# Two residual graph layers, edge messages then aggregation, over 128 graphs

A Trainium2 kernel in raw Bass, and a series of changes to it. Each change is traced through the code, then its result is given.

Each engine but sync runs `step(b, u)` over the 128 graphs as a software pipeline: three lead steps, six unrolled graphs per trip of a hardware loop, and four tail steps. In a step the scalar engine seeds places of the three-deep PSUM `ring`, the tensor engine gathers neighbour terms into them with one-hot matrices, and the vector engine sums their positive parts into `acc`. Two further PSUM tensors of one bank each are shared: `prep` holds `pq_ps`, `out1_ps` and `out2_ps`, and `post` holds the transposes and the row codes. Gpsimd finishes the sums, the second normalisation and the bias. Only counted semaphores order the engines, and most waits compare a count with the graph number.

## The inputs

The reference program's inputs, by name, type and shape:

~~~text
x: float32 [128, 128, 64]
adj: float32 [128, 128, 128]
L0_gnn_W1: float32 [128, 192]
L0_gnn_b1: float32 [192]
L0_gnn_W2: float32 [192, 64]
L0_gnn_b2: float32 [64]
L1_gnn_W: float32 [64, 64]
~~~

## The kernel

This version passes the check below.

~~~python
from contextlib import ExitStack
import concourse.bass as bass
from concourse import mybir
F32 = mybir.dt.float32
F16 = mybir.dt.float16
I32 = mybir.dt.int32
ALU = mybir.AluOpType
ACT = mybir.ActivationFunctionType
AX_X = mybir.AxisListType.X
EPS = 1e-5
SLOTS = 4
BANKS = 2
PER_BANK = SLOTS // BANKS
RING = 3
REGULAR = 4
CHUNKS = REGULAR + 1
COVERED = REGULAR * SLOTS
PARTS = 8
GROUP = 2
QUAD = 4
HOT_RING = 6
BODY = 6
STORE = 4
def gnn_kernel(nc, x, adjT, W1a, W1b, b1, W2, b2, W3T, CONSTS, out):
    N, B, F = x.shape
    H = W1a.shape[1]
    O = W2.shape[1]
    H2 = H - N
    ROW = PER_BANK * H
    PER_PART = B // PARTS
    QUADS = PER_PART // QUAD
    GROUPS = PARTS // GROUP
    LOOPED = (N - COVERED) // SLOTS
    SHIFT = SLOTS.bit_length() - 1
    assert N == 128 and B == N and F == O and N < H <= 256 and ROW <= 512 and 2 * H + 2 * O <= 512 and 4 * N <= 512
    assert BODY % 2 == 0 and CHUNKS * BODY % RING == 0 and REGULAR * BODY // 2 % HOT_RING == 0 and HOT_RING == REGULAR + 2 and 1 << SHIFT == SLOTS and QUADS + 2 <= RING * BANKS
    with ExitStack() as ctx:
        def sb(name, shape, dt=F32):
            return ctx.enter_context(nc.sbuf_tensor(name, shape, dt))
        def sem(name):
            return ctx.enter_context(nc.semaphore(name))
        x_all = sb("x_all", [N, B, F])
        adj_all = sb("adj_all", [N, B, N])
        mask_all = sb("mask_all", [N, B, N], F16)
        code_kj = mask_all
        code_jk = sb("code_jk", [N, B, N], F16)
        w_pq = sb("w_pq", [F + 1, 2 * H])
        w2a = sb("w2a", [N, O])
        w2b = sb("w2b", [H2, O])
        w3t = sb("w3t", [F, O])
        b2_rows = sb("b2_rows", [N, O])
        consts = sb("consts", [N, 3, N])
        before, ident, count = consts[:, 0, :], consts[:, 1, :], consts[:, 2, :]
        loop_codes = sb("loop_codes", [N, SLOTS])
        to_scale = sb("to_scale", [N, 4])
        to_scale_i = to_scale[:, :].bitcast(I32)
        ones_row = sb("ones_row", [1, N])
        ident_h = sb("ident_h", [N, N], F16)
        count_h = sb("count_h", [N, N], F16)
        ones_h = sb("ones_h", [1, N], F16)
        count_off = sb("count_off", [1, N], F16)
        ones = sb("ones", [N, N])
        half_power = sb("half_power", [N, 1])
        rstd1 = sb("rstd1", [N, B])
        shift1 = sb("shift1", [N, B])
        deg = sb("deg", [N, B])
        any_loops = sb("any_loops", [1, 1], I32)
        loops = sb("loops", [1, 2, B], I32)
        first_row = sb("first_row", [N, B])
        end_row = sb("end_row", [N, B])
        first_code = sb("first_code", [N, B], F16)
        spare = sb("spare", [N, B])
        h1 = sb("h1", [N, 2, F])
        h1T = sb("h1T", [F + 1, N])
        P = sb("P", [N, 2, H])
        PQ = sb("PQ", [N, 2, 2, 2 * H], F16)
        onehot_space = sb("onehot_space", [N, HOT_RING, SLOTS, N])
        onehot = onehot_space[:, :, :, :].bitcast(F16).rearrange("p c s (g n) -> p c s g n", g=2)
        scratch = onehot_space[:, :, :, :].rearrange("p c s n -> p (c s n)")
        stats1 = scratch[:, 0:6 * B].rearrange("p (b k) -> p b k", k=6)
        mom = scratch[:, 6 * B:10 * B].rearrange("p (k b) -> p k b", b=B)
        rows = scratch[:, 10 * B:11 * B]
        fits = scratch[:, 11 * B:12 * B]
        too_many = scratch[:, 12 * B:13 * B]
        edges_i = scratch[:, 13 * B:14 * B].bitcast(I32)
        rows_i = scratch[:, 14 * B:15 * B].bitcast(I32)
        owned = scratch[:, 15 * B:16 * B]
        upto = scratch[:, 16 * B:17 * B]
        w1b = scratch[0:F, 19 * B:19 * B + H]
        coder = scratch[:, 21 * B:22 * B].bitcast(F16)[:, 0:N]
        onehot_row = sb("onehot_row", [N, SLOTS, N], F16)
        from_first = sb("from_first", [N, N], F16)
        owner = sb("owner", [N, 2, N], F16)
        ownerT = sb("ownerT", [N, 2, N])
        code_row = sb("code_row", [N, N], F16)
        start = sb("start", [N, ROW])
        acc = sb("acc", [N, 2, BANKS, ROW])
        relu_row = sb("relu_row", [N, BANKS, ROW])
        hmT = sb("hmT", [N, 2, N])
        bias = sb("bias", [N, F])
        stats2 = sb("stats2", [N, 6])
        mv = sb("mv", [N, 2, 2])
        ve2 = sb("ve2", [N, 1])
        neg2 = sb("neg2", [N, 1])
        rstd2 = sb("rstd2", [N, 2])
        shift2 = sb("shift2", [N, 2])
        h2 = sb("h2", [N, F])
        aggT = sb("aggT", [F, N])
        ring = ctx.enter_context(nc.psum_tensor("ring", [N, RING, BANKS, 512], F32))
        prep = ctx.enter_context(nc.psum_tensor("prep", [N, 512], F32))
        post = ctx.enter_context(nc.psum_tensor("post", [N, 512], F32))
        bank = [ring[:, k // BANKS, k % BANKS, :] for k in range(RING * BANKS)]
        tables = bank[-1].rearrange("p (k b) -> p k b", b=B)
        pq_ps, out1_ps, out2_ps = prep[:, 0:2 * H], prep[:, 2 * H:2 * H + O], prep[:, 2 * H + O:2 * H + 2 * O]
        hmT_ps = (post[:, 0:N], post[0:H2, N:2 * N])
        h1T_ps, aggT_ps = post[0:F, 2 * N:3 * N], post[0:F, 3 * N:4 * N]
        code_row_ps, ownerT_ps = post[:, 0:N], post[:, N:2 * N]
        consts_in = sem("consts_in")
        first_weights_in = sem("first_weights_in")
        weights_in = sem("weights_in")
        x_in = [sem(f"x_in{g}") for g in range(PARTS)]
        adj_in = [sem(f"adj_in{g}") for g in range(PARTS)]
        weights_ready = sem("weights_ready")
        mask_ready = sem("mask_ready")
        codes_summed = sem("codes_summed")
        code_kj_ready = sem("code_kj_ready")
        code_jk_ready = sem("code_jk_ready")
        late_codes_ready = sem("late_codes_ready")
        largest_ready = sem("largest_ready")
        largest_seen = sem("largest_seen")
        rows_counted = sem("rows_counted")
        fits_ready = sem("fits_ready")
        owned_ready = sem("owned_ready")
        owned_sums = sem("owned_sums")
        tables_ready = sem("tables_ready")
        ring_ready = sem("ring_ready")
        stats1_ready = sem("stats1_ready")
        moments_ready = sem("moments_ready")
        norm1_ready = sem("norm1_ready")
        dve_step = sem("dve_step")
        pool_step = sem("pool_step")
        h1_ready = sem("h1_ready")
        transposed = sem("transposed")
        mixed = sem("mixed")
        h1T_ready = sem("h1T_ready")
        p_ready = sem("p_ready")
        pq_ready = sem("pq_ready")
        p_part_ready = sem("p_part_ready")
        start_ready = sem("start_ready")
        onehot_ready = sem("onehot_ready")
        from_ready = sem("from_ready")
        owner_ready = sem("owner_ready")
        rows_summed = sem("rows_summed")
        rows_ready = sem("rows_ready")
        onehot_row_ready = sem("onehot_row_ready")
        seeded = sem("seeded")
        gathered = sem("gathered")
        summed = sem("summed")
        relu_row_ready = sem("relu_row_ready")
        onehot_loop_ready = sem("onehot_loop_ready")
        loop_codes_ready = sem("loop_codes_ready")
        loop_seeded = sem("loop_seeded")
        loop_gathered = sem("loop_gathered")
        loop_summed = sem("loop_summed")
        half_ready = sem("half_ready")
        hm_ready = sem("hm_ready")
        half_row_ready = sem("half_row_ready")
        hm_row_ready = sem("hm_row_ready")
        hmT_ready = sem("hmT_ready")
        bias_ready = sem("bias_ready")
        xb_ready = sem("xb_ready")
        x1_ready = sem("x1_ready")
        stats2_ready = sem("stats2_ready")
        mv_ready = sem("mv_ready")
        ve2_ready = sem("ve2_ready")
        rstd2_ready = sem("rstd2_ready")
        neg2_ready = sem("neg2_ready")
        norm2_ready = sem("norm2_ready")
        h2_ready = sem("h2_ready")
        aggT_ready = sem("aggT_ready")
        y_ready = sem("y_ready")
        stored = sem("stored")
        HEAD, TAIL = 3, 4
        LATE = PARTS - 2
        def lead(step, lo=-HEAD, hi=0):
            for b in range(lo, hi):
                step(b, b % BODY)
        def graphs(eng, step):
            for b in range(BODY):
                step(b, b)
            rounds = (B - HEAD) // BODY
            with eng.Fori(1, rounds) as t:
                for u in range(BODY):
                    step(t * BODY + u, u)
            for b in range(rounds * BODY, B + TAIL):
                step(b, b % BODY)
        def exists(b):
            return not isinstance(b, int) or 0 <= b < B
        def first_graph(b):
            return isinstance(b, int) and b == 0
        def place(u, i):
            return (CHUNKS * u + i) % RING
        def hot_place(pair, i):
            return (REGULAR * pair + i) % HOT_RING
        def load(eng, which, b):
            return eng.value_load(loops[0:1, which, bass.ds(b, 1)], min_val=0,
                                  max_val=LOOPED * (1 if which else B))
        def has_loops(eng):
            return eng.snap(eng.value_load(any_loops[0:1, 0:1], min_val=0, max_val=B))
        until = {}
        for eng in (nc.tensor, nc.scalar, nc.vector, nc.gpsimd):
            until[eng.engine] = eng.alloc_register("until")
        def wait_apart(eng, semaphore, value):
            if not isinstance(value, int):
                eng.reg_mov(until[eng.engine], value)
                eng.wait_ge(weights_ready, 1)
                value = until[eng.engine]
            eng.wait_ge(semaphore, value)
        block = ctx.enter_context(nc.Block())
        @block.sync
        def _(sp):
            sp.dma_start(consts[:, :, :], CONSTS).then_inc(consts_in, 16)
            for g in range(PARTS):
                b = slice(g * PER_PART, (g + 1) * PER_PART)
                sp.dma_start(adj_all[:, b, :], adjT[:, b, :]).then_inc(adj_in[g], 16)
                sp.dma_start(x_all[:, b, :], x[:, b, :]).then_inc(x_in[g], 16)
            with sp.Fori(0, B // STORE) as t:
                sp.wait_ge(y_ready, t * STORE + STORE)
                b = bass.ds(t * STORE, STORE)
                sp.dma_start(out[:, b, :], x_all[:, b, :]).then_inc(stored, 16)
            sp.wait_ge(stored, 16 * B // STORE)
        @block.tensor
        def _(pe):
            def codes(g):
                pe.wait_ge(mask_ready, g + 1)
                for q in range(QUADS):
                    quad = g * QUADS + q
                    later = not isinstance(g, int) or g > 0
                    if later:
                        pe.wait_ge(code_kj_ready, quad - QUADS + 1)
                    nc.tensor.matmul(bank[q], coder, mask_all[:, bass.ds(QUAD * quad, QUAD), :], start=True, stop=True)
                    if q >= 2 or later:
                        if isinstance(g, int) and quad - 2 >= LATE * QUADS:
                            pe.wait_ge(late_codes_ready, quad - 2 - LATE * QUADS + 1)
                        else:
                            pe.wait_ge(code_jk_ready, quad - 2 + 1)
                    for i in range(QUAD):
                        mask = mask_all[:, QUAD * quad + i, :]
                        last = nc.tensor.matmul(bank[QUADS + q % 2][:, i * N:(i + 1) * N], mask, coder, start=True, stop=True)
                    last.then_inc(codes_summed, 1)
            codes(0)
            pe.wait_ge(largest_ready, 1)
            nc.tensor.matmul(post[0:1, 0:F + 1], to_scale[0:F + 1, 0:1], ident[0:F + 1, 0:F + 1], start=True,
                             stop=True).then_inc(largest_seen, 1)
            pe.wait_ge(largest_ready, 2)
            nc.tensor.matmul(post[:, N:N + 1], ones_row[:, :], to_scale[0:1, 1:2], start=True, stop=True).then_inc(largest_seen, 1)
            with pe.Fori(1, LATE) as g:
                codes(g)
            pe.wait_ge(weights_ready, 2)
            def gather(to, parts, hot):
                for s in range(SLOTS):
                    dst = ring[:, to, s // PER_BANK, s % PER_BANK * H:(s % PER_BANK + 1) * H]
                    for part in range(2):
                        last = nc.tensor.matmul(dst, hot(s), parts[:, part, H:2 * H], start=False, stop=(part == 1),
                                                skip_group_check=True)
                return last
            some_loops = []
            def step(b, u):
                main = exists(b)
                parts = PQ[:, u % 2]
                for i in range(CHUNKS):
                    if main:
                        if i == 0:
                            pe.wait_ge(pq_ready, b + 1)
                        if i < REGULAR:
                            if u % 2 == 0:
                                pe.wait_ge(onehot_ready, b * (REGULAR // 2) + i + 1)
                            hot = lambda s: onehot[:, hot_place(u // 2, i), s, u % 2, :]
                            pe.wait_ge(seeded, b * REGULAR + i + 1)
                        else:
                            pe.wait_ge(p_part_ready, b + 1)
                            pe.wait_ge(summed, b * REGULAR + 2)
                            for bank_ in range(BANKS):
                                for part in range(2):
                                    nc.tensor.matmul(ring[:, place(u, i), bank_, 0:ROW].rearrange("p (s h) -> p s h", h=H),
                                                     owner[:, u % 2, :],
                                                     parts[:, part, 0:H].unsqueeze(1).broadcast_to([N, PER_BANK, H]),
                                                     start=(part == 0), stop=False, skip_group_check=True)
                            pe.wait_ge(onehot_row_ready, b + 1)
                            hot = lambda s: onehot_row[:, s, :]
                        gather(place(u, i), parts, hot).then_inc(gathered, 1)
                    if i == 0 and main:
                        pe.wait_ge(owner_ready, b + 1)
                        if exists(b - 4):
                            pe.wait_ge(aggT_ready, b - 3)
                        elif exists(b - 2):
                            pe.wait_ge(hmT_ready, b - 1)
                        else:
                            pe.wait_ge(h1T_ready, b + 2)
                        own = owner[:, u % 2, :]
                        nc.tensor.matmul(code_row_ps, code_jk[:, b, :], own, start=True, stop=False)
                        nc.tensor.matmul(code_row_ps, first_code[:, bass.ds(b, 1)].broadcast_to([N, N]), own, start=False, stop=False)
                        nc.tensor.matmul(code_row_ps, ones_h[:, :], count_off[:, :], start=False, stop=True)
                        nc.tensor.matmul(ownerT_ps, own, ident_h[:, :], start=True, stop=True).then_inc(rows_summed, 1)
                    if i == 1:
                        if exists(b - 5):
                            pe.wait_ge(y_ready, b - 4)
                        elif exists(b):
                            pe.wait_ge(pq_ready, b + 1)
                        if exists(b + 1):
                            pe.wait_ge(h1T_ready, b + 2)
                            last = nc.tensor.matmul(pq_ps, h1T[:, :], w_pq[:, :], start=True, stop=True)
                        if exists(b - 2):
                            pe.wait_ge(hmT_ready, b - 1)
                            nc.tensor.matmul(out1_ps, hmT[:, 0, :], w2a[:, :], start=True, stop=False)
                            last = nc.tensor.matmul(out1_ps, hmT[0:H2, 1, :], w2b[:, :], start=False, stop=True)
                        if exists(b - 4):
                            pe.wait_ge(aggT_ready, b - 3)
                            last = nc.tensor.matmul(out2_ps, aggT[:, :], w3t[:, :], start=True, stop=True)
                        if exists(b + 1) or exists(b - 2) or exists(b - 4):
                            last.then_inc(mixed, 1)
                    if i == 3:
                        if main:
                            pe.wait_ge(rows_ready, b + 1)
                        if exists(b + 2):
                            pe.wait_ge(h1_ready, b + 3)
                            last = nc.tensor.matmul(h1T_ps, h1[:, u % 2, :], ident, start=True, stop=True)
                        if exists(b - 1):
                            pe.wait_ge(hm_ready, b)
                            pe.wait_ge(hm_row_ready, b)
                            hm, hm_row = acc[:, (u + 1) % 2, 0, 0:H], relu_row[:, 0, 0:H]
                            for k, h in enumerate((slice(0, N), slice(N, H))):
                                nc.tensor.matmul(hmT_ps[k], hm[:, h], ident, start=True, stop=False)
                                last = nc.tensor.matmul(hmT_ps[k], hm_row[:, h], ownerT[:, (u + 1) % 2, :], start=False, stop=True)
                        if exists(b - 3):
                            pe.wait_ge(h2_ready, b - 2)
                            last = nc.tensor.matmul(aggT_ps, h2[:, :], adj_all[:, b - 3, :], start=True, stop=True)
                        if exists(b + 2) or exists(b - 1) or exists(b - 3):
                            last.then_inc(transposed, 1)
                if main:
                    if first_graph(b):
                        some_loops.append(has_loops(nc.tensor))
                    with nc.tensor.If(some_loops[0] > 0):
                        first, n = load(nc.tensor, 0, b), load(nc.tensor, 1, b)
                        with nc.tensor.If(n > 0):
                            with nc.tensor.Fori(0, n) as k:
                                pe.wait_ge(onehot_loop_ready, first + k + 1)
                                pe.wait_ge(loop_seeded, first + k + 1)
                                gather(place(u, CHUNKS), parts, lambda s: onehot_row[:, s, :]).then_inc(loop_gathered, 1)
            lead(step, hi=-1)
            codes(LATE)
            lead(step, lo=-1)
            codes(LATE + 1)
            pe.wait_ge(rows_counted, 1)
            nc.tensor.matmul(tables[:, 0, :], ones[:, :], rows, start=True, stop=True)
            nc.tensor.matmul(tables[:, 1, :], rows, ones[:, :], start=True, stop=True).then_inc(rows_summed, 1)
            pe.wait_ge(owned_ready, 1)
            nc.tensor.matmul(tables[:, 2, :], upto, owned, start=True, stop=True)
            nc.tensor.matmul(tables[:, 3, :], too_many, before, start=True, stop=True).then_inc(owned_sums, 1)
            pe.wait_ge(code_kj_ready, B // QUAD)
            pe.wait_ge(late_codes_ready, (PARTS - LATE) * QUADS)
            for k in range(RING * BANKS - 1):
                nc.tensor.matmul(bank[k], ident_h[:, :], code_jk[:, 0:QUAD, :], start=True, stop=True)
            pe.wait_ge(tables_ready, 1)
            nc.tensor.matmul(bank[-1], ident_h[:, :], code_jk[:, 0:QUAD, :], start=True, stop=True).then_inc(ring_ready, 1)
            graphs(nc.tensor, step)
        @block.scalar
        def _(act):
            with nc.allow_non_contiguous_dma("small weights"):
                for dst, src in ((w_pq[0:F, 0:H], W1a), (w1b, W1b), (w_pq[F:F + 1, 0:H], b1)):
                    act.dma_start(dst, src).then_inc(first_weights_in, 16)
                for dst, src in ((w2a[:, :], W2[0:N, :]), (w2b[:, :], W2[N:H, :]), (w3t[:, :], W3T),
                                 (b2_rows[:, :], b2.partition_broadcast(N))):
                    act.dma_start(dst, src).then_inc(weights_in, 16)
            def codes(g):
                for q in range(QUADS):
                    quad = g * QUADS + q
                    b = bass.ds(QUAD * quad, QUAD)
                    wait_apart(act, codes_summed, quad + 1)
                    nc.scalar.copy(code_kj[:, b, :], bank[q].rearrange("p (b j) -> p b j", b=QUAD)).then_inc(code_kj_ready, 1)
                    if not isinstance(g, int) or g < LATE:
                        nc.scalar.copy(code_jk[:, b, :], bank[QUADS + q % 2].rearrange("p (b k) -> p b k", b=QUAD)).then_inc(code_jk_ready, 1)
            codes(0)
            with nc.scalar.Fori(1, LATE) as g:
                codes(g)
            def seed(to, src):
                dst = ring[:, to, :, 0:ROW].rearrange("p a (s h) -> p a s h", h=H)
                return nc.scalar.copy(dst, src.unsqueeze(1).unsqueeze(1).broadcast_to([N, BANKS, PER_BANK, H]))
            def start_sums(b):
                nc.scalar.activation(start[:, 0:H], pq_ps[:, 0:H], ACT.Relu, scale=spare[:, bass.ds(b, 1)]).then_inc(start_ready, 1)
            some_loops = []
            def step(b, u):
                main = exists(b)
                for i in range(CHUNKS):
                    if main and i < REGULAR:
                        if i == 0:
                            act.wait_ge(p_ready, b + 1)
                        if i in (0, 1) and exists(b - 1):
                            act.wait_ge(summed, b * REGULAR - 1 + i)
                        if i == 2 and exists(b - 1):
                            act.wait_ge(relu_row_ready, b)
                        if i == 3:
                            act.wait_ge(summed, b * REGULAR + 1)
                        seed(place(u, i), P[:, u % 2, :]).then_inc(seeded, 1)
                    if i == 0 and exists(b + 1):
                        act.wait_ge(transposed, b + 2)
                        if main:
                            act.wait_ge(mixed, b + 1)
                        nc.scalar.copy(h1T[0:F, :], h1T_ps).then_inc(h1T_ready, 1)
                    if i == 0 and exists(b - 2):
                        act.wait_ge(transposed, b + 2)
                        if exists(b - 3):
                            act.wait_ge(mixed, b + 1)
                        nc.scalar.copy(hmT[:, 0, :], hmT_ps[0])
                        nc.scalar.copy(hmT[0:H2, 1, :], hmT_ps[1]).then_inc(hmT_ready, 1)
                    if i == 0 and exists(b - 4):
                        act.wait_ge(transposed, b + 2)
                        if exists(b - 5):
                            act.wait_ge(mixed, b + 1)
                        nc.scalar.copy(aggT[:, :], aggT_ps).then_inc(aggT_ready, 1)
                    if i == 1 and exists(b - 1):
                        act.wait_ge(gathered, b * CHUNKS)
                        if exists(b - 2):
                            act.wait_ge(transposed, b + 2)
                        nc.scalar.activation(relu_row[:, :, :], ring[:, place(u, -1), :, 0:ROW], ACT.Relu).then_inc(relu_row_ready, 1)
                    if i == 2 and main:
                        act.wait_ge(rows_summed, b + 2)
                        if exists(b - 1):
                            act.wait_ge(onehot_row_ready, b)
                        nc.scalar.copy(code_row[:, :], code_row_ps)
                        if exists(b - 2):
                            act.wait_ge(transposed, b + 2)
                        nc.scalar.copy(ownerT[:, u % 2, :], ownerT_ps).then_inc(rows_ready, 1)
                    if i == 3 and exists(b + 1):
                        act.wait_ge(mixed, b + 2)
                        if exists(b - 1):
                            act.wait_ge(gathered, b * CHUNKS)
                        nc.scalar.copy(PQ[:, (u + 1) % 2, 0, :], pq_ps)
                        nc.scalar.copy(P[:, (u + 1) % 2, :], pq_ps[:, 0:H]).then_inc(p_ready, 1)
                        if main:
                            start_sums(b + 1)
                    if i == 4 and exists(b - 3):
                        k = (u + 1) % 2
                        wait_apart(act, norm2_ready, b - 2)
                        if exists(b - 4):
                            act.wait_ge(transposed, b + 2)
                        nc.scalar.activation(h2[:, :], x_all[:, b - 3, :], ACT.Relu, bias=shift2[:, k:k + 1],
                                             scale=rstd2[:, k:k + 1]).then_inc(h2_ready, 1)
                    if i == 4 and exists(b + 3):
                        if exists(b + 1):
                            act.wait_ge(transposed, b + 2)
                        nc.scalar.activation(h1[:, (u + 1) % 2, :], x_all[:, b + 3, :], ACT.Relu, bias=shift1[:, bass.ds(b + 3, 1)],
                                             scale=rstd1[:, bass.ds(b + 3, 1)]).then_inc(h1_ready, 1)
                if main:
                    if first_graph(b):
                        some_loops.append(has_loops(nc.scalar))
                    with nc.scalar.If(some_loops[0] > 0):
                        first, n = load(nc.scalar, 0, b), load(nc.scalar, 1, b)
                        with nc.scalar.If(n > 0):
                            act.wait_ge(summed, b * REGULAR + 3)
                            with nc.scalar.Fori(0, n) as k:
                                wait_apart(act, loop_summed, first + k + 1)
                                seed(place(u, CHUNKS), P[:, u % 2, :]).then_inc(loop_seeded, 1)
                            wait_apart(act, loop_summed, first + n + 1)
                            act.reg_mov(until[act.engine], first + n)
            act.wait_ge(norm1_ready, 1)
            lead(step, hi=-1)
            codes(LATE)
            lead(step, lo=-1)
            codes(LATE + 1)
            act.wait_ge(norm1_ready, GROUPS)
            act.wait_ge(tables_ready, 1)
            act.wait_ge(pq_ready, 1)
            start_sums(0)
            act.wait_ge(ring_ready, 1)
            graphs(nc.scalar, step)
        @block.vector
        def _(dve):
            done = [0]
            def chain(ins):
                done[0] += 1
                ins.then_inc(dve_step, 1)
                dve.wait_ge(dve_step, done[0])
            nc.vector.memset(ones[:, :], 1.0)
            nc.vector.memset(ones_row[:, :], 1.0)
            nc.vector.memset(half_power[:, :], -0.5)
            nc.vector.memset(ones_h[:, :], 1.0)
            nc.vector.memset(start[:, :], 0.0)
            nc.vector.memset(h1T[F:F + 1, :], 1.0).then_inc(loop_summed, 1)
            nc.vector.memset(w_pq[F:F + 1, H:2 * H], 0.0)
            dve.wait_ge(consts_in, 16)
            nc.vector.tensor_tensor(upto, before, ident, ALU.add)
            nc.vector.scalar_tensor_tensor(coder, before, 2.0, ident, ALU.mult, ALU.add)
            nc.vector.tensor_scalar(count_h[:, :], count, 1.0, None, ALU.mult)
            nc.vector.tensor_scalar(count_off[:, :], count[0:1, :], -2.0 * SLOTS, None, ALU.mult)
            nc.vector.tensor_scalar(ident_h[:, :], ident, 1.0, None, ALU.mult).then_inc(weights_ready, 1)
            def mask(g):
                b = slice(g * PER_PART, (g + 1) * PER_PART)
                dve.wait_ge(adj_in[g], 16)
                nc.vector.tensor_scalar(mask_all[:, b, :], adj_all[:, b, :], 0.0, None, ALU.is_gt).then_inc(mask_ready, 1)
            def scale():
                dve.wait_ge(first_weights_in, 16 * 3)
                nc.vector.tensor_scalar(w_pq[0:F, H:2 * H], w1b, -1.0, None, ALU.mult)
                chain(nc.vector.tensor_tensor(w_pq[0:F, 0:H], w_pq[0:F, 0:H], w1b, ALU.add))
                nc.vector.tensor_reduce(to_scale[0:F + 1, 0:1], w_pq[:, :], AX_X, ALU.max, apply_absolute_value=True).then_inc(largest_ready, 1)
                dve.wait_ge(largest_seen, 1)
                nc.vector.tensor_reduce(to_scale[0:1, 1:2], post[0:1, 0:F + 1], AX_X, ALU.max).then_inc(largest_ready, 1)
                dve.wait_ge(largest_seen, 2)
                chain(nc.vector.tensor_copy(to_scale[:, 2:3], post[:, N:N + 1]))
                exponent = 1 << 23
                chain(nc.vector.tensor_scalar(to_scale_i[:, 3:4], to_scale_i[:, 2:3], 255 * exponent, None, ALU.bitwise_and))
                chain(nc.vector.tensor_scalar(to_scale_i[:, 3:4], to_scale_i[:, 3:4], float((127 - 100) * exponent), None, ALU.max))
                nc.vector.tensor_scalar(to_scale_i[:, 2:3], to_scale_i[:, 3:4], -1.0, float((2 * 127 + 8) * exponent), ALU.mult, ALU.add)
                chain(nc.vector.tensor_scalar(to_scale_i[:, 3:4], to_scale_i[:, 3:4], float(-8 * exponent), None, ALU.add))
                nc.vector.tensor_scalar(w_pq[:, :], w_pq[:, :], to_scale[0:F + 1, 2:3], None, ALU.mult).then_inc(weights_ready, 1)
            def late_codes(g):
                for q in range(QUADS):
                    b = slice((g * QUADS + q) * QUAD, (g * QUADS + q + 1) * QUAD)
                    dve.wait_ge(codes_summed, g * QUADS + q + 1)
                    nc.vector.tensor_copy(code_jk[:, b, :], bank[QUADS + q % 2].rearrange("p (b k) -> p b k", b=QUAD)).then_inc(late_codes_ready, 1)
            def second_part(b, u):
                nc.vector.tensor_tensor(PQ[:, u % 2, 1, H:2 * H], pq_ps[:, H:2 * H], PQ[:, u % 2, 0, H:2 * H],
                                        ALU.subtract).then_inc(pq_ready, 1)
            m_even, m_odd, s_even, s_odd = (stats1[:, :, k] for k in (1, 4, 2, 5))
            for g in range(PARTS):
                mask(g)
                if g == 0:
                    scale()
                if g > LATE:
                    late_codes(g - 1)
                dve.wait_ge(x_in[g], 16)
                for b in range(g * PER_PART, (g + 1) * PER_PART):
                    last = nc.vector.bn_stats(stats1[:, b, :], x_all[:, b, :])
                if g % GROUP < GROUP - 1:
                    continue
                last.then_inc(stats1_ready, 1)
                dve.wait_ge(stats1_ready, g // GROUP + 1)
                b = slice((g - GROUP + 1) * PER_PART, (g + 1) * PER_PART)
                nc.vector.tensor_tensor(mom[:, 0, b], m_even[:, b], m_odd[:, b], ALU.add)
                nc.vector.tensor_tensor(mom[:, 1, b], m_even[:, b], m_odd[:, b], ALU.subtract)
                chain(nc.vector.tensor_tensor(mom[:, 2, b], s_even[:, b], s_odd[:, b], ALU.add))
                nc.vector.tensor_scalar(mom[:, 0, b], mom[:, 0, b], -0.5, None, ALU.mult)
                nc.vector.tensor_scalar(mom[:, 2, b], mom[:, 2, b], 1.0 / F, EPS, ALU.mult, ALU.add)
                chain(nc.vector.scalar_tensor_tensor(mom[:, 3, b], mom[:, 1, b], 0.25, mom[:, 1, b], ALU.mult, ALU.mult))
                nc.vector.tensor_tensor(mom[:, 3, b], mom[:, 3, b], mom[:, 2, b], ALU.add).then_inc(moments_ready, 1)
            dve.wait_ge(weights_in, 16 * 4)
            nc.vector.tensor_scalar(w2a[:, :], w2a[:, :], to_scale[:, 3:4], None, ALU.mult)
            nc.vector.tensor_scalar(w2b[:, :], w2b[:, :], to_scale[0:H2, 3:4], None, ALU.mult).then_inc(weights_ready, 1)
            late_codes(LATE + 1)
            dve.wait_ge(code_jk_ready, LATE * QUADS)
            dve.wait_ge(late_codes_ready, (PARTS - LATE) * QUADS)
            chain(nc.vector.tensor_scalar(rows_i, code_jk[:, :, N - 1], float(1 + 2 * (SLOTS - 1 - COVERED)), 0.0, ALU.add, ALU.max))
            chain(nc.vector.tensor_scalar(rows_i, rows_i, SHIFT + 1, None, ALU.arith_shift_right))
            nc.vector.tensor_copy(rows, rows_i).then_inc(rows_counted, 1)
            chain(nc.vector.tensor_scalar(edges_i, code_jk[:, :, N - 1], 1.0, None, ALU.add))
            chain(nc.vector.tensor_scalar(edges_i, edges_i, 1, None, ALU.arith_shift_right))
            chain(nc.vector.tensor_copy(deg[:, :], edges_i))
            dve.wait_ge(p_ready, 1)
            second_part(0, 0)
            dve.wait_ge(rows_summed, 1)
            dve.wait_ge(rows_counted, 1)
            chain(nc.vector.tensor_scalar(fits, tables[:, 0, :], float(N), None, ALU.is_le))
            nc.vector.tensor_scalar(too_many, tables[:, 1, :], float(N), None, ALU.is_gt)
            nc.vector.tensor_tensor(owned, rows, fits, ALU.mult).then_inc(owned_ready, 1)
            dve.wait_ge(owned_ready, 1)
            chain(nc.vector.scalar_tensor_tensor(spare[:, :], owned, -float(SLOTS), deg[:, :], ALU.mult, ALU.add))
            chain(nc.vector.scalar_tensor_tensor(spare[:, :], fits, float(SLOTS * LOOPED), spare[:, :], ALU.mult, ALU.add))
            chain(nc.vector.tensor_scalar(spare[:, :], spare[:, :], -float(COVERED + SLOTS * LOOPED), -1.0 / BANKS, ALU.add, ALU.mult))
            nc.vector.tensor_scalar(loops[0:1, 1, :], fits[0:1, :], -float(LOOPED), float(LOOPED), ALU.mult, ALU.add)
            dve.wait_ge(owned_sums, 1)
            nc.vector.tensor_scalar(loops[0:1, 0, :], tables[0:1, 3, :], float(LOOPED), None, ALU.mult)
            nc.vector.tensor_copy(end_row[:, :], tables[:, 2, :])
            nc.vector.tensor_scalar(any_loops[:, :], tables[0:1, 3, B - 1:B], fits[0:1, B - 1:B], 1.0, ALU.subtract, ALU.add)
            chain(nc.vector.tensor_tensor(first_row[:, :], tables[:, 2, :], owned, ALU.subtract))
            nc.vector.tensor_scalar(first_code[:, :], first_row[:, :], 2.0 * SLOTS, None, ALU.mult).then_inc(tables_ready, 1)
            dve.wait_ge(tables_ready, 1)
            dve.wait_ge(norm1_ready, GROUPS)
            def hot(pair, u, i, s):
                return nc.vector.tensor_scalar(onehot[:, hot_place(u // 2, i), s, :, :], code_kj[:, bass.ds(2 * pair, 2), :],
                                               2.0 * (SLOTS * i + s) + 1.0, None, ALU.is_equal)
            def consume(u, to, first):
                so_far = start[:, :].unsqueeze(1).broadcast_to([N, BANKS, ROW]) if first else acc[:, u % 2]
                return nc.vector.scalar_tensor_tensor(acc[:, u % 2], ring[:, to, :, 0:ROW], 0.0, so_far, ALU.max,
                                                      ALU.subtract if first else ALU.add)
            some_loops = []
            def step(b, u):
                main = exists(b)
                at = bass.ds(b + 1, 1)
                for i in range(CHUNKS):
                    k = i if u % 2 == 0 else i - 1 + REGULAR
                    if (i > 0 if u % 2 else i < REGULAR) and exists(b - u % 2 + 2):
                        for s in range(k % 2 * 2, k % 2 * 2 + 2):
                            last = hot((b - u % 2) // 2 + 1, u - u % 2 + 2, k // 2, s)
                        if k % 2:
                            last.then_inc(onehot_ready, 1)
                    if main and i < REGULAR:
                        if i == 0:
                            dve.wait_ge(start_ready, b + 1)
                            if exists(b - 2):
                                dve.wait_ge(transposed, b + 2)
                        else:
                            dve.wait_ge(summed, b * REGULAR + i)
                        dve.wait_ge(gathered, b * CHUNKS + i + 1)
                        consume(u, place(u, i), i == 0).then_inc(summed, 1)
                    if i == 0 and exists(b + 1):
                        if main:
                            dve.wait_ge(owner_ready, b + 1)
                        nc.vector.tensor_scalar(from_first[:, :], count_h[:, :], first_row[:, at], None, ALU.is_ge).then_inc(from_ready, 1)
                    if i == 1 and exists(b + 1):
                        dve.wait_ge(from_ready, b + 2)
                        nc.vector.scalar_tensor_tensor(owner[:, (u + 1) % 2, :], count_h[:, :], end_row[:, at], from_first[:, :], ALU.is_lt,
                                                       ALU.mult).then_inc(owner_ready, 1)
                    if i == 2 and main:
                        dve.wait_ge(rows_ready, b + 1)
                        for s in range(SLOTS):
                            last = nc.vector.tensor_scalar(onehot_row[:, s, :], code_row[:, :], 2.0 * (COVERED + s) + 1.0, None,
                                                           ALU.is_equal)
                        last.then_inc(onehot_row_ready, 1)
                    if i == 3 and exists(b - 2):
                        dve.wait_ge(xb_ready, b - 1)
                        dve.wait_ge(mixed, b + 2)
                        if exists(b + 1):
                            dve.wait_ge(start_ready, b + 2)
                        nc.vector.tensor_tensor(x_all[:, b - 2, :], x_all[:, b - 2, :], out1_ps, ALU.add).then_inc(x1_ready, 1)
                    if i == 3 and main and exists(b + 1):
                        dve.wait_ge(start_ready, b + 2)
                        second_part(b + 1, u + 1)
                    if i == 3 and exists(b - 2):
                        wait_apart(dve, x1_ready, b - 1)
                        nc.vector.bn_stats(stats2[:, :], x_all[:, b - 2, :]).then_inc(stats2_ready, 1)
                    if i == 4 and exists(b - 4):
                        dve.wait_ge(mixed, b + 2)
                        nc.vector.tensor_tensor(x_all[:, b - 4, :], x_all[:, b - 4, :], out2_ps, ALU.add).then_inc(y_ready, 1)
                    if i == 4 and exists(b - 2):
                        wait_apart(dve, stats2_ready, b - 1)
                        nc.vector.bn_aggr(mv[:, u % 2, :], stats2[:, :]).then_inc(mv_ready, 1)
                if main:
                    if first_graph(b):
                        some_loops.append(has_loops(nc.vector))
                    with nc.vector.If(some_loops[0] > 0):
                        first, n = load(nc.vector, 0, b), load(nc.vector, 1, b)
                        with nc.vector.If(n > 0):
                            with nc.vector.Fori(0, n) as k:
                                edges = bass.ds(k * SLOTS + COVERED, SLOTS)
                                wait_apart(dve, summed, b * REGULAR + REGULAR)
                                dve.wait_ge(gathered, b * CHUNKS + CHUNKS)
                                nc.vector.tensor_scalar(loop_codes[:, :], count_h[:, edges], 2.0, 1.0, ALU.mult,
                                                        ALU.add).then_inc(loop_codes_ready, 1)
                                wait_apart(dve, loop_codes_ready, first + k + 1)
                                for s in range(SLOTS):
                                    last = nc.vector.tensor_scalar(onehot_row[:, s, :], code_kj[:, b, :],
                                                                   loop_codes[:, s:s + 1], None, ALU.is_equal)
                                last.then_inc(onehot_loop_ready, 1)
                                dve.wait_ge(loop_summed, first + k + 1)
                                dve.wait_ge(loop_gathered, first + k + 1)
                                consume(u, place(u, CHUNKS), False).then_inc(loop_summed, 1)
            lead(step)
            graphs(nc.vector, step)
        @block.gpsimd
        def _(pool):
            for g in range(GROUPS):
                b = slice(g * GROUP * PER_PART, (g + 1) * GROUP * PER_PART)
                pool.wait_ge(moments_ready, g + 1)
                nc.gpsimd.tensor_tensor(rstd1[:, b], mom[:, 3, b], half_power[:, :].broadcast_to([N, GROUP * PER_PART]),
                                        ALU.pow).then_inc(pool_step, 1)
                pool.wait_ge(pool_step, g + 1)
                nc.gpsimd.tensor_tensor(shift1[:, b], mom[:, 0, b], rstd1[:, b], ALU.mult).then_inc(norm1_ready, 1)
            some_loops = []
            def step(b, u):
                if exists(b - 1):
                    if first_graph(b - 1):
                        some_loops.append(has_loops(nc.gpsimd))
                    with nc.gpsimd.If(some_loops[0] > 0):
                        pool.wait_ge(loop_summed, load(nc.gpsimd, 0, b - 1) + load(nc.gpsimd, 1, b - 1) + 1)
                    pool.wait_ge(summed, b * REGULAR)
                    half = acc[:, (u + 1) % 2, 0, :]
                    nc.gpsimd.tensor_tensor(half, half, acc[:, (u + 1) % 2, 1, :], ALU.add).then_inc(half_ready, 1)
                    pool.wait_ge(half_ready, b)
                    nc.gpsimd.tensor_tensor(half[:, 0:H], half[:, 0:H], half[:, H:2 * H], ALU.add).then_inc(hm_ready, 1)
                if exists(b - 3):
                    k = (u + 1) % 2
                    wait_apart(pool, mv_ready, b - 2)
                    nc.gpsimd.tensor_scalar(ve2[:, :], mv[:, k, 1:2], EPS, None, ALU.add).then_inc(ve2_ready, 1)
                    pool.wait_ge(ve2_ready, b - 2)
                    if exists(b - 4):
                        pool.wait_ge(norm2_ready, b - 3)
                    if exists(b - 5):
                        pool.wait_ge(h2_ready, b - 4)
                    nc.gpsimd.tensor_tensor(rstd2[:, k:k + 1], ve2[:, :], half_power[:, :], ALU.pow).then_inc(rstd2_ready, 1)
                    pool.wait_ge(rstd2_ready, b - 2)
                    nc.gpsimd.tensor_tensor(neg2[:, :], mv[:, k, 0:1], rstd2[:, k:k + 1], ALU.mult).then_inc(neg2_ready, 1)
                    wait_apart(pool, neg2_ready, b - 2)
                    nc.gpsimd.tensor_scalar(shift2[:, k:k + 1], neg2[:, :], -1.0, None, ALU.mult).then_inc(norm2_ready, 1)
                if exists(b - 1):
                    pool.wait_ge(relu_row_ready, b)
                    half = relu_row[:, 0, :]
                    nc.gpsimd.tensor_tensor(half, half, relu_row[:, 1, :], ALU.add).then_inc(half_row_ready, 1)
                    pool.wait_ge(half_row_ready, b)
                    nc.gpsimd.tensor_tensor(half[:, 0:H], half[:, 0:H], half[:, H:2 * H], ALU.add).then_inc(hm_row_ready, 1)
                if exists(b + 1):
                    pool.wait_ge(p_ready, b + 2)
                    nc.gpsimd.tensor_tensor(PQ[:, (u + 1) % 2, 1, 0:H], P[:, (u + 1) % 2, :], PQ[:, (u + 1) % 2, 0, 0:H],
                                            ALU.subtract).then_inc(p_part_ready, 1)
                if exists(b - 1):
                    wait_apart(pool, h1_ready, b)
                    if exists(b - 2):
                        pool.wait_ge(xb_ready, b - 1)
                    nc.gpsimd.tensor_tensor(bias[:, :], b2_rows[:, :], deg[:, bass.ds(b - 1, 1)].broadcast_to([N, F]),
                                            ALU.mult).then_inc(bias_ready, 1)
                    wait_apart(pool, bias_ready, b)
                    nc.gpsimd.tensor_tensor(x_all[:, b - 1, :], x_all[:, b - 1, :], bias[:, :], ALU.add).then_inc(xb_ready, 1)
            lead(step)
            pool.wait_ge(tables_ready, 1)
            graphs(nc.gpsimd, step)
def kernel(x, adj, L0_gnn_W1, L0_gnn_b1, L0_gnn_W2, L0_gnn_b2, L1_gnn_W):
    import numpy as np
    import concourse.bacc as bacc
    from concourse.bass_utils import run_bass_kernel_spmd
    F = x.shape[2]
    N = x.shape[1]
    k = np.arange(N)
    arrays = {
        "x_nbf": np.ascontiguousarray(np.asarray(x).transpose(1, 0, 2)),
        "adj_kbj": np.ascontiguousarray(np.asarray(adj).transpose(2, 0, 1)),
        "w1a": np.ascontiguousarray(np.asarray(L0_gnn_W1)[:F]),
        "w1b": np.ascontiguousarray(np.asarray(L0_gnn_W1)[F:]),
        "b1": np.ascontiguousarray(np.asarray(L0_gnn_b1)[None, :]),
        "w2": np.ascontiguousarray(L0_gnn_W2),
        "b2": np.ascontiguousarray(L0_gnn_b2),
        "w3t": np.ascontiguousarray(np.asarray(L1_gnn_W).T),
        "consts": np.stack([k[:, None] < k, k[:, None] == k, np.broadcast_to(k, (N, N))], 1).astype(np.float32),
    }
    nc = bacc.Bacc("TRN2", target_bir_lowering=False, num_devices=1)
    args = [nc.dram_tensor(n + "_dram", a.shape, mybir.dt.from_np(a.dtype), kind="ExternalInput").ap()
            for n, a in arrays.items()]
    out = nc.dram_tensor("out_dram", arrays["x_nbf"].shape, F32, kind="ExternalOutput").ap()
    gnn_kernel(nc, *args, out)
    r = run_bass_kernel_spmd(nc, [{n + "_dram": a for n, a in arrays.items()}], core_ids=[0])
    return np.ascontiguousarray(r.results[0]["out_dram"].transpose(1, 0, 2))
~~~

## The check

Each version is built for the chip and then run in the instruction-level simulator with its race detector on. The run must end, and the outputs must be finite and agree with the reference within bounds. A version can fail by a data race (a PSUM bank conflict among them), a semaphore race, a deadlock, NaN or inf, wrong values, a read of memory that it has not written, or a refusal by the build. The simulator fills memory that was never written with NaN and refuses most reads of bytes that still belong to an earlier tile.

## Change 1, to the kernel above

~~~diff
--- before.py
+++ after.py
@@ -302,14 +302,13 @@
                         nc.tensor.matmul(code_row_ps, first_code[:, bass.ds(b, 1)].broadcast_to([N, N]), own, start=False, stop=False)
                         nc.tensor.matmul(code_row_ps, ones_h[:, :], count_off[:, :], start=False, stop=True)
                         nc.tensor.matmul(ownerT_ps, own, ident_h[:, :], start=True, stop=True).then_inc(rows_summed, 1)
-                    if i == 1:
+                    if i == 0:
                         if exists(b - 5):
                             pe.wait_ge(y_ready, b - 4)
+                        elif exists(b - 3):
+                            pe.wait_ge(x1_ready, b - 2)
                         elif exists(b):
                             pe.wait_ge(pq_ready, b + 1)
-                        if exists(b + 1):
-                            pe.wait_ge(h1T_ready, b + 2)
-                            last = nc.tensor.matmul(pq_ps, h1T[:, :], w_pq[:, :], start=True, stop=True)
                         if exists(b - 2):
                             pe.wait_ge(hmT_ready, b - 1)
                             nc.tensor.matmul(out1_ps, hmT[:, 0, :], w2a[:, :], start=True, stop=False)
@@ -317,9 +316,12 @@
                         if exists(b - 4):
                             pe.wait_ge(aggT_ready, b - 3)
                             last = nc.tensor.matmul(out2_ps, aggT[:, :], w3t[:, :], start=True, stop=True)
-                        if exists(b + 1) or exists(b - 2) or exists(b - 4):
+                        if (exists(b - 2) or exists(b - 4)) and not exists(b + 1):
                             last.then_inc(mixed, 1)
-                    if i == 3:
+                    if i == 1 and exists(b + 1):
+                        pe.wait_ge(h1T_ready, b + 2)
+                        nc.tensor.matmul(pq_ps, h1T[:, :], w_pq[:, :], start=True, stop=True).then_inc(mixed, 1)
+                    if i == 2:
                         if main:
                             pe.wait_ge(rows_ready, b + 1)
                         if exists(b + 2):
~~~

The tensor engine now issues the `out1_ps` and `out2_ps` matmuls at `i == 0`, leaves the `pq_ps` matmul at `i == 1`, and moves the transposes into `post` from `i == 3` to `i == 2`. Two things are to be checked: whether every reader of `prep` has finished before the matmuls at `i == 0` write it, and whether each wait at `i == 2` can be met without later tensor-engine work.

`prep` is `[N, 512]` in F32, one 2 KiB bank, so every reader of it counts. In step `b - 1` the vector engine reads it in the `out1_ps` addition, then `second_part`, then the `out2_ps` addition. The first two stand behind `start_ready` at `b + 1`, raised by the scalar engine's last read of `pq_ps`. From step 5 on, `y_ready` at `b - 4` is that `out2_ps` addition. Steps 2 to 4 have none before them, and `pq_ready` at `b + 1`, awaited at the top of the step, follows the other reads. The writes at `i == 0` therefore come after all reads.

At `i == 2`, `rows_ready` needs `rows_summed` at `b + 2`, from `i == 0`. `hm_ready` needs `summed` at 4b and `hm_row_ready` needs `gathered` at 5b, both from graph `b - 1`. `h1_ready` at `b + 3` dates from scalar step `b - 1`. `h2_ready` comes from scalar `i == 4`, behind `mixed` at `b + 2`, which the `pq_ps` matmul supplies at `i == 1`. No wait needs a later matmul.

Verdict: it passes the check.

Result: the version passed the check.

## Change 2, on top of change 1

~~~diff
--- before.py
+++ after.py
@@ -180,6 +180,7 @@
         aggT_ready = sem("aggT_ready")
         y_ready = sem("y_ready")
         stored = sem("stored")
+        HOT_AT = (0, 1, 3, 4)
         HEAD, TAIL = 3, 4
         LATE = PARTS - 2
         def lead(step, lo=-HEAD, hi=0):
@@ -337,8 +338,16 @@
                         if exists(b - 3):
                             pe.wait_ge(h2_ready, b - 2)
                             last = nc.tensor.matmul(aggT_ps, h2[:, :], adj_all[:, b - 3, :], start=True, stop=True)
-                        if exists(b + 2) or exists(b - 1) or exists(b - 3):
+                        if (exists(b + 2) or exists(b - 3)) and not exists(b - 1):
                             last.then_inc(transposed, 1)
+                    if i == 3 and exists(b - 1):
+                        pe.wait_ge(hm_ready, b)
+                        pe.wait_ge(hm_row_ready, b)
+                        hm, hm_row = acc[:, (u + 1) % 2, 0, 0:H], relu_row[:, 0, 0:H]
+                        for k, h in enumerate((slice(0, N), slice(N, H))):
+                            nc.tensor.matmul(hmT_ps[k], hm[:, h], ident, start=True, stop=False)
+                            last = nc.tensor.matmul(hmT_ps[k], hm_row[:, h], ownerT[:, (u + 1) % 2, :], start=False, stop=True)
+                        last.then_inc(transposed, 1)
                 if main:
                     if first_graph(b):
                         some_loops.append(has_loops(nc.tensor))
@@ -388,8 +397,9 @@
             def seed(to, src):
                 dst = ring[:, to, :, 0:ROW].rearrange("p a (s h) -> p a s h", h=H)
                 return nc.scalar.copy(dst, src.unsqueeze(1).unsqueeze(1).broadcast_to([N, BANKS, PER_BANK, H]))
-            def start_sums(b):
-                nc.scalar.activation(start[:, 0:H], pq_ps[:, 0:H], ACT.Relu, scale=spare[:, bass.ds(b, 1)]).then_inc(start_ready, 1)
+            def start_sums(b, u):
+                act.wait_ge(p_ready, b + 1)
+                nc.scalar.activation(start[:, 0:H], P[:, u % 2, :], ACT.Relu, scale=spare[:, bass.ds(b, 1)]).then_inc(start_ready, 1)
             some_loops = []
             def step(b, u):
                 main = exists(b)
@@ -439,8 +449,6 @@
                             act.wait_ge(gathered, b * CHUNKS)
                         nc.scalar.copy(PQ[:, (u + 1) % 2, 0, :], pq_ps)
                         nc.scalar.copy(P[:, (u + 1) % 2, :], pq_ps[:, 0:H]).then_inc(p_ready, 1)
-                        if main:
-                            start_sums(b + 1)
                     if i == 4 and exists(b - 3):
                         k = (u + 1) % 2
                         wait_apart(act, norm2_ready, b - 2)
@@ -448,6 +456,8 @@
                             act.wait_ge(transposed, b + 2)
                         nc.scalar.activation(h2[:, :], x_all[:, b - 3, :], ACT.Relu, bias=shift2[:, k:k + 1],
                                              scale=rstd2[:, k:k + 1]).then_inc(h2_ready, 1)
+                    if i == 4 and main and exists(b + 1):
+                        start_sums(b + 1, u + 1)
                     if i == 4 and exists(b + 3):
                         if exists(b + 1):
                             act.wait_ge(transposed, b + 2)
@@ -472,8 +482,7 @@
             codes(LATE + 1)
             act.wait_ge(norm1_ready, GROUPS)
             act.wait_ge(tables_ready, 1)
-            act.wait_ge(pq_ready, 1)
-            start_sums(0)
+            start_sums(0, 0)
             act.wait_ge(ring_ready, 1)
             graphs(nc.scalar, step)
         @block.vector
@@ -589,12 +598,6 @@
                 main = exists(b)
                 at = bass.ds(b + 1, 1)
                 for i in range(CHUNKS):
-                    k = i if u % 2 == 0 else i - 1 + REGULAR
-                    if (i > 0 if u % 2 else i < REGULAR) and exists(b - u % 2 + 2):
-                        for s in range(k % 2 * 2, k % 2 * 2 + 2):
-                            last = hot((b - u % 2) // 2 + 1, u - u % 2 + 2, k // 2, s)
-                        if k % 2:
-                            last.then_inc(onehot_ready, 1)
                     if main and i < REGULAR:
                         if i == 0:
                             dve.wait_ge(start_ready, b + 1)
@@ -604,6 +607,12 @@
                             dve.wait_ge(summed, b * REGULAR + i)
                         dve.wait_ge(gathered, b * CHUNKS + i + 1)
                         consume(u, place(u, i), i == 0).then_inc(summed, 1)
+                    if i in HOT_AT and exists(b - u % 2 + 2):
+                        k = HOT_AT.index(i) + u % 2 * REGULAR
+                        for s in range(k % 2 * 2, k % 2 * 2 + 2):
+                            last = hot((b - u % 2) // 2 + 1, u - u % 2 + 2, k // 2, s)
+                        if k % 2:
+                            last.then_inc(onehot_ready, 1)
                     if i == 0 and exists(b + 1):
                         if main:
                             dve.wait_ge(owner_ready, b + 1)
@@ -618,21 +627,21 @@
                             last = nc.vector.tensor_scalar(onehot_row[:, s, :], code_row[:, :], 2.0 * (COVERED + s) + 1.0, None,
                                                            ALU.is_equal)
                         last.then_inc(onehot_row_ready, 1)
-                    if i == 3 and exists(b - 2):
+                    if i == 3 and main and exists(b + 1):
+                        dve.wait_ge(p_ready, b + 2)
+                        second_part(b + 1, u + 1)
+                    if i == 4 and exists(b - 2):
                         dve.wait_ge(xb_ready, b - 1)
                         dve.wait_ge(mixed, b + 2)
                         if exists(b + 1):
-                            dve.wait_ge(start_ready, b + 2)
+                            dve.wait_ge(p_ready, b + 2)
                         nc.vector.tensor_tensor(x_all[:, b - 2, :], x_all[:, b - 2, :], out1_ps, ALU.add).then_inc(x1_ready, 1)
-                    if i == 3 and main and exists(b + 1):
-                        dve.wait_ge(start_ready, b + 2)
-                        second_part(b + 1, u + 1)
-                    if i == 3 and exists(b - 2):
-                        wait_apart(dve, x1_ready, b - 1)
-                        nc.vector.bn_stats(stats2[:, :], x_all[:, b - 2, :]).then_inc(stats2_ready, 1)
                     if i == 4 and exists(b - 4):
                         dve.wait_ge(mixed, b + 2)
                         nc.vector.tensor_tensor(x_all[:, b - 4, :], x_all[:, b - 4, :], out2_ps, ALU.add).then_inc(y_ready, 1)
+                    if i == 4 and exists(b - 2):
+                        wait_apart(dve, x1_ready, b - 1)
+                        nc.vector.bn_stats(stats2[:, :], x_all[:, b - 2, :]).then_inc(stats2_ready, 1)
                     if i == 4 and exists(b - 2):
                         wait_apart(dve, stats2_ready, b - 1)
                         nc.vector.bn_aggr(mv[:, u % 2, :], stats2[:, :]).then_inc(mv_ready, 1)
~~~

The `hmT_ps` matmuls are also issued at `i == 3`, `start_sums` reads `P` instead of `pq_ps`, and the vector engine reorders `hot`, `second_part`, `x1_ready` and `bn_stats` work. Two things are to be checked: whether `transposed` rises once per step, after that step's last write to `post`, and whether `p_ready` keeps the vector and scalar engines' accesses to `prep` apart.

Steps −2 to 0 have no graph `b - 1`, so `transposed` rises at `i == 2`. Steps 1 to 128 raise it on the last `hmT_ps` matmul at `i == 3`, and steps 129 and 130 at `i == 2` again: 133 rises, one per step, each on the step's last write to `post`. The matmuls at `i == 3` rewrite `hmT_ps` from the same `acc`, `relu_row` and `ownerT`, whose next writers wait for `transposed` at `b + 3`. The copies out of `hmT_ps` wait for that count too.

In step `b` the scalar engine reads `prep` only in the two copies at `i == 3`, and the second raises `p_ready` to `b + 2`. `second_part` and the `out1_ps` addition wait for it, and the `out2_ps` addition follows them. The next scalar copies wait for `mixed` at `b + 3`, a matmul issued after step `b`'s last vector read of `prep`: `pq_ready` covers it for tensor steps 0 to 2, `x1_ready` for 3 and 4, `y_ready` from 5. The two engines stay apart. Each `hot` call stands at or after its old place among the `consume` calls, so it overwrites no one-hot matrix sooner, and `start` is rewritten behind `summed` at 4b + 1, awaited at scalar `i == 3`.

Verdict: it passes the check.

Result: the version passed the check.

## Change 3, to the kernel above

~~~diff
--- before.py
+++ after.py
@@ -180,6 +180,7 @@
         aggT_ready = sem("aggT_ready")
         y_ready = sem("y_ready")
         stored = sem("stored")
+        HOT_AT = (0, 1, 3, 4)
         HEAD, TAIL = 3, 4
         LATE = PARTS - 2
         def lead(step, lo=-HEAD, hi=0):
@@ -602,6 +603,12 @@
                             dve.wait_ge(summed, b * REGULAR + i)
                         dve.wait_ge(gathered, b * CHUNKS + i + 1)
                         consume(u, place(u, i), i == 0).then_inc(summed, 1)
+                    if i in HOT_AT and exists(b - u % 2 + 2):
+                        k = HOT_AT.index(i) + u % 2 * REGULAR
+                        for s in range(k % 2 * 2, k % 2 * 2 + 2):
+                            last = hot((b - u % 2) // 2 + 1, u - u % 2 + 2, k // 2, s)
+                        if k % 2:
+                            last.then_inc(onehot_ready, 1)
                     if i == 0 and exists(b + 1):
                         if main:
                             dve.wait_ge(owner_ready, b + 1)
@@ -616,7 +623,10 @@
                             last = nc.vector.tensor_scalar(onehot_row[:, s, :], code_row[:, :], 2.0 * (COVERED + s) + 1.0, None,
                                                            ALU.is_equal)
                         last.then_inc(onehot_row_ready, 1)
-                    if i == 3 and exists(b - 2):
+                    if i == 3 and main and exists(b + 1):
+                        dve.wait_ge(p_ready, b + 2)
+                        second_part(b + 1, u + 1)
+                    if i == 4 and exists(b - 2):
                         dve.wait_ge(xb_ready, b - 1)
                         dve.wait_ge(mixed, b + 2)
                         if exists(b + 1):
~~~

The vector engine gains a `hot` block driven by `HOT_AT` and a `second_part` call behind `p_ready`, beside the existing ones, and the `out1_ps` addition moves to `i == 4`. Two things are to be checked: whether each count of `onehot_ready` and `pq_ready` still stands for the data its waiter reads, and whether `x1_ready` can reach `b - 1` before `bn_stats` at `i == 3`.

In lead step −2, `u` is 4. At `i == 0` the existing block has `k` = 0 and issues `hot(0, 6, 0, 0)` and `hot(0, 6, 0, 1)`. The added block then finds 0 in `HOT_AT`, computes `k` = 0, and issues the same two calls. `main` is false, so no `consume` and no wait lies between, and with `k % 2` equal to 0 neither block raises a semaphore. The third instruction writes `onehot[:, 0, 0, :, :]` over the first with nothing ordering them: a data race on `onehot_space`. On a chip this pair alone would store equal bytes. The counts are wrong as well: `onehot_ready` would rise four times per step for two chunks, and `pq_ready` twice per graph from graph 1 on.

`x1_ready` is raised only by the `out1_ps` addition, now at `i == 4`, while `bn_stats` at `i == 3` waits for `b - 1`. In step 2 it would need 1 with the count at 0, ahead of that addition on the same queue. That stall lies four steps after step −2, so the race is met first.

Verdict: it fails with a data race.

Result: the version failed with a data race.

~~~text
RaceCondition: Single-core race (core 0)
WRITE(onehot_space) without proper synchronization with prior op WRITE(onehot_space) which is DVE instruction #216, but this WRITE is only synchronized with DVE instructions through #215.
Prior Instruction I-5568 : DVE TensorScalarPtr wait:S[norm1_ready]>=4 out=[dt.float16@onehot_space_set:[[6144, 128], [1, 256]]] in=[dt.float16@mask_all_set:[[16384, 128], [1, 256]], 1] op0=AluOpType.is_equal reverse0=False op1=AluOpType.bypass reverse1=False apply_transpose=False is_tensor_scalar_addr=False is_scalar_tensor_tensor=False is_tensor_tensor_scan=False negate_second_output=False 
[cut]
~~~

## Change 4, on top of change 2

~~~diff
--- before.py
+++ after.py
@@ -306,8 +306,6 @@
                     if i == 0:
                         if exists(b - 5):
                             pe.wait_ge(y_ready, b - 4)
-                        elif exists(b - 3):
-                            pe.wait_ge(x1_ready, b - 2)
                         elif exists(b):
                             pe.wait_ge(pq_ready, b + 1)
                         if exists(b - 2):
@@ -328,13 +326,6 @@
                         if exists(b + 2):
                             pe.wait_ge(h1_ready, b + 3)
                             last = nc.tensor.matmul(h1T_ps, h1[:, u % 2, :], ident, start=True, stop=True)
-                        if exists(b - 1):
-                            pe.wait_ge(hm_ready, b)
-                            pe.wait_ge(hm_row_ready, b)
-                            hm, hm_row = acc[:, (u + 1) % 2, 0, 0:H], relu_row[:, 0, 0:H]
-                            for k, h in enumerate((slice(0, N), slice(N, H))):
-                                nc.tensor.matmul(hmT_ps[k], hm[:, h], ident, start=True, stop=False)
-                                last = nc.tensor.matmul(hmT_ps[k], hm_row[:, h], ownerT[:, (u + 1) % 2, :], start=False, stop=True)
                         if exists(b - 3):
                             pe.wait_ge(h2_ready, b - 2)
                             last = nc.tensor.matmul(aggT_ps, h2[:, :], adj_all[:, b - 3, :], start=True, stop=True)
~~~

The tensor engine drops the `x1_ready` wait at `i == 0` and the `hmT_ps` matmuls at `i == 2`, keeping those at `i == 3`. Two things are to be checked: whether `transposed` still rises once per step after all writes to `post`, and whether the remaining waits at `i == 0` order the previous read of `out1_ps` before its next write for every `b`.

In steps 1 to 128 `transposed` rises on the last `hmT_ps` matmul at `i == 3`, after the `h1T_ps` and `aggT_ps` matmuls at `i == 2`. Steps −2 to 0, 129 and 130 have no `hmT_ps` work and raise it at `i == 2`. That is one rise per step, after the last write to `post`.

At `i == 0`, `y_ready` serves from `b = 5` on, and `pq_ready` at `b + 1` serves `b` = 0 to 4. In vector step 2, `second_part(3, 3)` at `i == 3` raises `pq_ready` to 4. Two `hot` calls at `i == 4` follow, and only then does the `out1_ps` addition of graph 0 read `prep`. Tensor step 3 waits for `pq_ready` 4, `seeded` 13, `owner_ready` 4 and `hmT_ready` 2. `seeded` and `hmT_ready` stand behind `summed` at 11, chunk 2 of graph 2. None of these follows the addition.

The matmul into `out1_ps` for graph 1 can thus write the bank while graph 0's sum is being read. The Trainium skill, "PSUM — Partial Sum Buffer", calls such access by two engines to one bank and quadrant a collision.

Verdict: it fails with a data race.

Result: the version failed with a data race.

~~~text
PsumBankConflict: PSUM bank conflict (core 0): PE WRITE(prep) and the earlier DVE READ(prep) both use PSUM bank 6, partitions 0-31, and nothing orders them: the earlier instruction is DVE instruction #291 and engine PE is only synchronized with DVE instructions through #288. Two engines may not access one 2048-byte PSUM bank within the same 32-partition quadrant at the same time, reads included and whether or not their bytes overlap (here partitions 0-127 on DVE and 0-127 on PE): the bank is one single-ported RAM per partition and the hardware does not arbitrate. On trn2 the NEFF runs to completion and NRT reports TRAINIUM_NC_ERROR_TYPE_PSUM_COLLISION (NRT_EXEC_COMPLETED_WITH_ERR, code 1004), a colliding read can return corrupted data and a colliding Activation or DVE write is mostly dropped; measured for every pairing of a PE write, an Activation read or write and a DVE read or write in one block, clean across quadrants and across banks. Order the two with a semaphore wait, or put them on different banks. (neuron-cc's scheduler fences such pairs, in a pass concourse does not run; Tile serializes the accesses to each PSUM bank.)
[cut]
~~~

## Change 5, on top of change 2

~~~diff
--- before.py
+++ after.py
@@ -328,13 +328,6 @@
                         if exists(b + 2):
                             pe.wait_ge(h1_ready, b + 3)
                             last = nc.tensor.matmul(h1T_ps, h1[:, u % 2, :], ident, start=True, stop=True)
-                        if exists(b - 1):
-                            pe.wait_ge(hm_ready, b)
-                            pe.wait_ge(hm_row_ready, b)
-                            hm, hm_row = acc[:, (u + 1) % 2, 0, 0:H], relu_row[:, 0, 0:H]
-                            for k, h in enumerate((slice(0, N), slice(N, H))):
-                                nc.tensor.matmul(hmT_ps[k], hm[:, h], ident, start=True, stop=False)
-                                last = nc.tensor.matmul(hmT_ps[k], hm_row[:, h], ownerT[:, (u + 1) % 2, :], start=False, stop=True)
                         if exists(b - 3):
                             pe.wait_ge(h2_ready, b - 2)
                             last = nc.tensor.matmul(aggT_ps, h2[:, :], adj_all[:, b - 3, :], start=True, stop=True)
~~~

The tensor engine drops the `hmT_ps` matmuls at `i == 2`, with their waits on `hm_ready` and `hm_row_ready`, and keeps those at `i == 3`. Two things are to be checked: whether `transposed` rises exactly once in each step, after its last write to `post`, and whether the `hmT_ps` matmuls at `i == 3` follow the scalar engine's reads of `code_row_ps` and `ownerT_ps`.

The rise at `i == 2` is guarded by `not exists(b - 1)`, so it serves steps −2 to 0, 129 and 130. In steps 1 to 128 the last of the four `hmT_ps` matmuls at `i == 3` raises `transposed`: 133 rises, one per step. Those matmuls are issued after the ones into `h1T_ps` and `aggT_ps`, and the Trainium skill, "TensorE: Matmul & The Clock Gate", states that matmuls complete in program order. Their `start=True` clears written bits, not data ("PSUM — Partial Sum Buffer"), so `aggT_ps` survives. The count follows every write to `post`.

`hmT_ps` overlaps `code_row_ps` and `ownerT_ps`. Scalar `i == 2` copies the first, then the second, and the second copy raises `rows_ready` to `b + 1`. The tensor engine awaits that at `i == 2`, ahead of the `i == 3` matmuls on its queue. Step 128 is not `main` and writes no row codes; graph 127's copies were awaited in step 127. At `i == 3`, `hm_ready` needs `summed` at 4b and `hm_row_ready` needs `gathered` at 5b, both already due from graph `b - 1`.

Verdict: it passes the check.

Result: the version passed the check.
